# Two cross-attention layers, each with routed and shared expert feed-forward

A Trainium2 kernel in raw Bass, and a series of changes to it. Each change is traced through the code, then its result is given.

The kernel keeps 16 tiles of 128 tokens in `X` and runs two layers of attention against a 120-row context, followed by shared experts and routed experts. Routed rows go to the DRAM buffers `buf0` and `buf1`; a loop of `E0` = 64 expert tiles in layer 0 and `NTL` = 160 in layer 1 loads them back through the row ring `BX`. The tensor engine transposes the rows in `turn_rows` and multiplies by the expert weights, the vector engine copies `XT` and finds destinations and weights in `matches`, the scalar engine applies `Silu` and scales `YT`, and gpsimd scatters the layer-0 results back in `put_back`. Most other storage is a region of `R` that is reused over time. Hand-placed semaphores order the engines and DMAs; `Once` skips a wait whose count the queue has already seen.

## The inputs

The reference program's inputs, by name, type and shape:

~~~text
x: float32 [8, 256, 256]
ctx_1024: float32 [8, 120, 256]
mask_1x1xSxS2_ik0: int32 [1, 1, 256, 120]
L0_xattn_w_q: float32 [256, 256]
L0_xattn_w_k: float32 [256, 256]
L0_xattn_w_v: float32 [256, 256]
L0_xattn_w_o: float32 [256, 256]
L0_ffn_gate_w: float32 [256, 64]
L0_ffn_shared_gate_w: float32 [256, 1]
L0_ffn_shared_gate_up_w: float32 [256, 1024]
L0_ffn_shared_down_w: float32 [512, 256]
L0_ffn_expert_gate_up_w: float32 [64, 256, 256]
L0_ffn_expert_down_w: float32 [64, 128, 256]
L1_xattn_W_q: float32 [256, 256]
L1_xattn_b_q: float32 [256]
L1_xattn_W_k: float32 [256, 256]
L1_xattn_b_k: float32 [256]
L1_xattn_W_v: float32 [256, 256]
L1_xattn_b_v: float32 [256]
L1_xattn_W_o: float32 [256, 256]
L1_xattn_b_o: float32 [256]
L1_ffn_gate_weight: float32 [32, 256]
L1_ffn_gate_bias: float32 [32]
L1_ffn_w_gate: float32 [32, 256, 128]
L1_ffn_w_up: float32 [32, 256, 128]
L1_ffn_w_down: float32 [32, 128, 256]
L1_ffn_shared_w_gate: float32 [256, 128]
L1_ffn_shared_w_up: float32 [256, 128]
L1_ffn_shared_w_down: float32 [128, 256]
L1_ffn_anchor_w_gate: float32 [16, 256, 64]
L1_ffn_anchor_w_up: float32 [16, 256, 64]
L1_ffn_anchor_w_down: float32 [16, 64, 256]
~~~

## The kernel

This version passes the check below. Parts that the changes do not touch are left out, as marked.

~~~python
import numpy as np
import concourse.bass as bass
from concourse import mybir
from contextlib import ExitStack
F32 = mybir.dt.float32
I32 = mybir.dt.int32
U32 = mybir.dt.uint32
ALU = mybir.AluOpType
ACT = mybir.ActivationFunctionType
AX = mybir.AxisListType
P = 128
D = 256
NT = 16
NB = 8
SK = 120
H = 16
ROW = 280
E0 = 64
CAP = 128
R1 = 32
NA = 16
E1 = R1 + NA
T1 = 128
TA = 32
K0 = 8
K1 = 7
NEW = 22
EARLY = 3
BIG = 65536.0
SEG = 17
DUM = R1 * SEG
SEG_A = DUM + 1
DUM_A = SEG_A + NA * SEG
BIG1 = 131072.0
OFF = 30000.0
NEG = -3.0e38
EPS = 1e-5
NTL = T1 + TA
AHEAD, EVERY = 48, 4
NU = 2 * NT
LEAD = 9
NR = 33856
# ... lines 43 to 68 left out
def tile_order():
    order, anchors = list(range(AHEAD)), list(range(T1, NTL))
    for i in range(AHEAD, T1):
        order.append(i)
        if (i + 1 - AHEAD) % EVERY == 0:
            order.append(anchors.pop(0))
    return order + anchors
ORDER = tile_order()
ROUTED = ORDER.index(T1 - 1) + 1
FIRST_A = ORDER.index(T1)
class Once:
    def __init__(self, engine, sems):
        self.engine, self.sems, self.had = engine, sems, {}
    def wait_ge(self, name, n):
        if n > self.had.get(name, 0):
            self.engine.wait_ge(self.sems[name], n)
            self.had[name] = n
class Chain:
    def __init__(self, sem):
        self.sem, self.n = sem, 0
    def up(self):
        self.n += 1
        return self.sem, 1
WNAMES = ["wq0", "wk0", "wv0", "wo0", "wq1", "wk1", "wv1", "wo1"]
SIGNALS = (
    ["l_c", "l_ct", "l_mask", "l_wr0", "l_s0", "l_small", "out"]
    + [f"l_x{i}" for i in range(4)] + ["l_" + n for n in WNAMES]
    + [f"sc{i}" for i in range(6)] + ["z_b0", "z_y0", "z_dum"]
    + [f"ew{i}" for i in range(NEW // 2)] + [f"bx{i}" for i in range(4)] + [f"yt{i}" for i in range(3)]
    + [f"yl{i}" for i in range(3)] + [f"w1_{i}" for i in range(8)] + [f"wa_{i}" for i in range(4)]
    + ["pad_s", "pad_a", "pad_b"] + [f"yf{i}" for i in range(4)] + [f"ya{i}" for i in range(4)]
    + ["p_z", "p_va", "p_set", "p_y", "p_xc"]
    + ["s_kt", "s_tr", "s_q", "s_v", "s_s", "s_t", "s_o", "s_wo", "s_h2t", "s_rt", "s_ps"]
    + ["s_gu", "s_dn", "s_ta", "s_g", "s_t2", "s_y", "s_tot", "s_tab"]
    + ["a_own", "a_kt", "a_ln", "a_ht", "a_q", "a_ex", "a_pt", "a_rc", "a_ln2", "a_h2t", "a_d", "a_sig", "a_ew", "a_sco"]
    + ["a_ss", "a_sl", "a_at", "a_yt"]
    + ["dv", "d_ln", "d_h", "d_v", "d_cap", "d_mx", "d_pt", "d_cx", "d_x", "d_ln2", "d_hr", "d_lg", "d_sn", "d_sel", "d_ps"]
    + ["d_sum", "d_ri", "d_as", "d_add", "d_xt", "d_wc", "d_di", "d_ac", "d_kt", "d_bq", "d_xc", "d_tot", "d_pad", "d_cnt"]
    + ["d_tab", "d_te", "d_xf", "d_out"]
)
def build(nc, a, out):
    place = constants()[1]
    ncst = sum(n for _, n in place.values())
    buf0 = nc.dram_tensor("buf0", [E0 * P, ROW], F32)
    buf1 = nc.dram_tensor("buf1", [(DUM_A + 1) * P, ROW], F32)
    yb0 = nc.dram_tensor("yb0", [2048 * K0, D], F32)
    yb1 = nc.dram_tensor("yb1", [2048 * 6, D], F32)
    yba = nc.dram_tensor("yba", [2048, D], F32)
    x_d = a["x"].rearrange("b s d -> (b s) d").rearrange("(n p) d -> p n d", p=P)
    out_d = out.rearrange("b s d -> (b s) d").rearrange("(n p) d -> p n d", p=P)
    with ExitStack() as ctx:
        def sb(name, shape, dt=F32):
            return ctx.enter_context(nc.sbuf_tensor(name, shape, dt))
        PS = ctx.enter_context(nc.psum_tensor("PS", [P, 8, 512], F32))
        C = sb("C", [P, ncst])
        def cst(name):
            o, n = place[name]
            return C[:, o:o + n]
        ident, upper, ones = cst("ident"), cst("upper"), cst("ones")
        X = sb("X", [P, NT, D])
        H2T = sb("H2T", [P, 2, NT * P])
        WS1 = sb("WS1", [P, 768])
        BX = sb("BX", [P, 4, ROW])
        XT = sb("XT", [P, 3, 2, P])
        SL = sb("SL", [P, 2, P])
        AC = sb("AC", [P, 3, P])
        AT = sb("AT", [P, 2, P])
        YT = sb("YT", [P, 3, D])
        DF = sb("DF", [P, 4])
        WC = sb("WC", [P, 8])
        DI = sb("DI", [P, NTL], I32)
        TE = sb("TE", [P, NTL])
        TI = sb("TI", [P, NTL], I32)
        JK = sb("JK", [P, 2, 2, 8])
        SS_ = sb("SS_", [P, 2, 512])
        AS_ = sb("AS_", [P, 4, 512])
        BO = sb("BO", [1, D])
        BQK = sb("BQK", [P, 4])
        GB = sb("GB", [P, R1])
        WR1 = sb("WR1", [P, 2, R1])
        SIG = sb("SIG", [P, NT])
        ST = sb("ST", [P, 4, 2, 6])
        MV = sb("MV", [P, 4, 2, 2])
        NW = sb("NW", [P, 4, 2, 2])
        MX = sb("MX", [P, 3, 8])
        BKM = sb("BKM", [P, 2])
        T2_ = sb("T2_", [P, 4, 64])
        KEY = sb("KEY", [P, 4, 64])
        SUM = sb("SUM", [P, 2, 64])
        M8 = sb("M8", [P, 4, 8])
        G8 = sb("G8", [P, 4, 4, 8])
        GS = sb("GS", [P, 4, 16])
        R8 = sb("R8", [P, 4, 2, 8])
        IX = sb("IX", [P, 4, 8], U32)
# ... lines 163 to 165 left out
        RI = sb("RI", [P, 6, 8], I32)
        K8 = sb("K8", [P, 4, 8])
        Z = sb("Z", [P, ROW])
        TU = sb("TU", [P, NTL], I32)
        PAD = sb("PAD", [P, E1], I32)
        TOT = sb("TOT", [P, E1])
        TIL = sb("TIL", [P, E1])
        CUM = sb("CUM", [P, E1])
        CNT = sb("CNT", [P, 8])
        CMP = sb("CMP", [P, E1])
        CNTG = sb("CNTG", [P, 4, 4])
        R = sb("R", [P, NR])
        at = [0]
        def reg(n):
            at[0] += n
            return R[:, at[0] - n:at[0]]
        CT = reg(1920).rearrange("p (c n) -> p c n", c=2)
        for_l0 = at[0]
        CAPM = reg(2 * SK).rearrange("p (n k) -> p n k", n=2)
        MSK = reg(2 * SK).rearrange("p (n k) -> p n k", n=2).bitcast(I32)
        MF = reg(2 * SK).rearrange("p (n k) -> p n k", n=2)
        LG = reg(256).rearrange("p (s e) -> p s e", s=4)
# ... lines 188 to 190 left out
        YLA = reg(4096)
        KALL = reg(3840).rearrange("p (c b e k) -> p c b e k", c=2, b=NB, e=2)
        AW0R = reg(4 * 512)
        AW0 = AW0R.rearrange("p (w c n) -> p w c n", w=4, c=2)
        VAR = reg(NB * 512)
        VA = VAR.rearrange("p (b g e n) -> p b g e n", b=NB, g=8, e=2)
        VAQ = VAR.rearrange("p (b g q d) -> p b g q d", b=NB, g=8, q=4)
        YL = [YLA[:, 0:2048], YLA[:, 2048:4096], AW0R]
        lo = at[0]
        HH = reg(2 * 512).rearrange("p (s n d) -> p s n d", s=2, n=2)
        HT = reg(2 * 512).rearrange("p (s c t) -> p s c t", s=2, c=2)
        QT = reg(2 * 512).rearrange("p (s c t) -> p s c t", s=2, c=2)
        SM = reg(3 * 960).rearrange("p (s h k) -> p s h k", s=3, h=8)
        PT = reg(4 * 512).rearrange("p (s h t) -> p s h t", s=4, h=4)
        CXT = reg(2 * 256).rearrange("p (s c t) -> p s c t", s=2, c=2)
        RCT = reg(2 * 256).rearrange("p (s n) -> p s n", s=2)
        HR = reg(6 * ROW).rearrange("p (s n) -> p s n", s=6)
        BV = reg(D)
        RP = reg(256).rearrange("p (s e) -> p s e", s=4)
        SEL = reg(256).rearrange("p (s e) -> p s e", s=4)
        EQ = reg(12 * R1).rearrange("p (s n) -> p s n", s=2)
        T1_ = reg(256).rearrange("p (s e) -> p s e", s=4)
        SG0R = reg(2048)
        SG0 = SG0R.rearrange("p (c n) -> p c n", c=2)
        AW1 = SG0R.rearrange("p (w c n) -> p w c n", w=4, c=2)
        SD0 = reg(1024).rearrange("p (c n) -> p c n", c=4)
        assert at[0] <= NR
        ring_at = [for_l0 + 2048 + 768 * i if i < 13 else lo + 768 * (i - 13) for i in range(NEW)]
        EWR = [R[:, o:o + 768] for o in ring_at]
        late = lo + 768 * (NEW - 13)
        SG0L = R[:, late:late + 2048].rearrange("p (c n) -> p c n", c=2)
        SD0L = R[:, late + 2048:late + 3072].rearrange("p (c n) -> p c n", c=4)
        W1 = R[:, 0:24576].rearrange("p (e n) -> p e n", e=R1)
        WA = R[:, 24576:28672].rearrange("p (l n) -> p l n", l=NA)
        WD = R[0:64, 28672:32768].rearrange("p (l n) -> p l n", l=NA)
        YF = R[:, 0:NT * 1536].rearrange("p (s n) -> p s n", s=NT)
        YA = R[:, 24576:24576 + NT * D].rearrange("p (s n) -> p s n", s=NT)
        CM3 = SG0R[:, 0:E1 * 16].rearrange("p (e j) -> p e j", j=16)
        PADF = SG0R[:, E1 * 16:E1 * 17]
        sg1 = WS1[:, 0:256].rearrange("p (c n) -> p c n", c=2)
# ... lines 231 to 237 left out
        S = {name: ctx.enter_context(nc.semaphore(name)) for name in SIGNALS}
        def chunks(name):
            return a[name].rearrange("(c p) n -> p c n", p=P)
        def aw(l, i):
            return (AW1 if l else AW0)[:, i, :, :]
        def ps_scores(u, half):
            return PS[:, (2 * u + half) % 3, :].rearrange("p (h k) -> p h k", k=P)[:, :, 0:SK]
        spot = {}
        def misc(*key):
            return PS[:, spot[key], 0:256]
        def two(ap):
            return ap.rearrange("p (c t) -> p c t", c=2)
        def mm(e, out_, pairs):
            for i, (left, right) in enumerate(pairs):
                m = e.matmul(out_, left, right, start=(i == 0), stop=(i == len(pairs) - 1))
            return m
        def tr2(e, out_, src):
            e.transpose(out_[:, 0:128], src[:, 0:128], ident)
            return e.transpose(out_[:, 128:256], src[:, 128:256], ident)
        def pause(n):
            for _ in range(n):
                yield
        def step(active):
            for g in list(active):
                if next(g, "end") == "end":
                    active.remove(g)
        def width(i):
            return P if ORDER[i] < T1 else 64
        def scattered(w, l, n):
            if l or n >= 0:
                s = n % 6
                w.wait_ge(f"sc{s}", (n // 6 + 1) * 128 if l == 0 else (3 if s < 4 else 2) * 128 + (n // 6 + 1) * 112)
        def waits_x(w, l, n):
            if l == 0:
                w.wait_ge(f"l_x{n // 4}", 16)
            elif n in (0, 2):
                w.wait_ge("d_xc", n // 2 + 1)
            else:
                w.wait_ge("p_xc", 1 if n == 1 else n - 1)
# ... lines 277 to 295 left out
        def _(e):
            w = Once(e, S)
            def attention(l, behind, ready):
# ... lines 299 to 301 left out
                def bank(*key, sem, n):
                    b = turns.pop(0)
                    turns.append(b)
                    if b in reader:
                        w.wait_ge(*reader[b])
                    reader[b] = (sem, n)
                    spot[(l,) + key] = b
                    return PS[:, b, 0:256]
# ... lines 310 to 323 left out
                def values_out(b):
                    w.wait_ge(f"l_{WNAMES[4 * l + 2]}", 16)
                    m = bank("v", b, sem="d_v", n=8 * l + b + 1)
                    mm(e, m[0:SK, :], [(CT[:, k, b * SK:b * SK + SK], wv[:, k, :]) for k in range(2)]).then_inc(S["s_v"], 1)
# ... lines 328 to 445 left out
                def tables():
                    while NT - 1 not in done:
                        yield
                    w.wait_ge("d_sum", 33)
                    m = bank("tot", sem="d_tot", n=1)
                    mm(e, m[:, 0:E1], [(ones, SUM[:, 0, 0:E1])]).then_inc(S["s_tot"], 1)
                    yield from pause(8)
                    w.wait_ge("d_cnt", 4)
                    bank("tab", sem="d_tab", n=1)
                    m = PS[:, spot[1, "tab"], :]
# ... lines 456 to 461 left out
            def shared(l, nchunk, gate, up, down, ready, groups):
                k = nchunk * groups[0]
                for g in groups:
# ... lines 465 to 468 left out
                    if l == 0:
                        w.wait_ge("l_s0", 32 if g < EARLY else 64)
                        w.wait_ge("d_cap", 64)
                        w.wait_ge("a_pt", 64)
# ... lines 473 to 479 left out
                    for i in range(nchunk):
                        ws = k % 2
                        if k > 1:
                            w.wait_ge("d_as", 16 * l + k - 1)
                        mm(e, PS[:, 2 * ws, :], [(gate(c, i), rhs[c]) for c in range(2)])
                        mm(e, PS[:, 2 * ws + 1, :], [(up(c, i), rhs[c]) for c in range(2)]).then_inc(S["s_gu"], 1)
                        k += 1
                        yield from pause(6)
                    for j in range(4):
                        n, bk = 4 * g + j, (4, 6)[j % 2]
                        w.wait_ge("d_as", 16 * l + k)
                        if n > 1:
                            w.wait_ge("d_add", 16 * l + n - 1)
                        mm(e, PS[:, bk, 0:256],
                           [(AS_[:, (z0 + i) % 4, j * P:j * P + P], down(i)) for i in range(nchunk)]).then_inc(S["s_dn"], 1)
                        yield from pause(3)
            ready0 = set()
            attention(0, [shared(0, 4, lambda c, i: SG0[:, c, i * P:i * P + P],
                                 lambda c, i: SG0[:, c, 512 + i * P:512 + i * P + P], lambda i: SD0[:, i, :],
                                 ready0, range(EARLY))], ready0)
            def turn_rows(i):
                j = i if i < E0 else i - E0
                w.wait_ge(f"bx{j % 4}", 16 * ((0 if i < E0 else 16) + j // 4 + 1))
                if j > 1:
                    w.wait_ge("d_xt", i - 1)
                tr2(e, PS[:, j % 2, 0:256], BX[:, j % 4, 0:D]).then_inc(S["s_ta"], 1)
            w.wait_ge("d_as", 4 * EARLY)
            w.wait_ge("d_add", 4 * EARLY)
            w.wait_ge("d_lg", 16)
            w.wait_ge("d_ps", 16)
            for i in range(E0 + 3):
                if i < E0:
                    turn_rows(i)
                if 0 <= i - 1 < E0:
                    j = i - 1
                    s = j % NEW
                    w.wait_ge("d_xt", j + 1)
                    w.wait_ge(f"ew{s // 2}", 32 * (j // NEW + 1))
                    if j > 1:
                        w.wait_ge("d_ac", j - 1)
                    for o in range(2):
                        x = mm(e, PS[:, 2 + j % 2, o * P:o * P + P],
                               [(EWR[s][:, k * 256 + o * P:k * 256 + o * P + P], XT[:, j % 3, k, :]) for k in range(2)])
                    x.then_inc(S["s_g"], 1)
                if 0 <= i - 3 < E0:
                    j = i - 3
                    w.wait_ge("d_ac", j + 1)
                    if j > 1:
                        w.wait_ge("a_yt", j - 1)
                    e.matmul(PS[:, 4 + j % 2, 0:256], AC[:, j % 3, :], EWR[j % NEW][:, 512:768], start=True, stop=True).then_inc(
                        S["s_y"], 1)
            w.wait_ge("d_xt", E0)
            w.wait_ge("d_ac", E0)
            w.wait_ge("a_yt", E0)
            for _ in shared(0, 4, lambda c, i: SG0L[:, c, i * P:i * P + P],
# ... lines 535 to 540 left out
            w.wait_ge("d_tab", 1)
            w.wait_ge("d_add", 32)
            w.wait_ge("d_as", 20)
            w.wait_ge("a_sco", 16)
            w.wait_ge("d_cx", 32)
            regs = {}
            for i in range(NTL + 3):
# ... lines 548 to 550 left out
                if 0 <= i - 1 < NTL:
                    j, wd = i - 1, width(i - 1)
                    w.wait_ge("d_xt", E0 + j + 1)
                    if ORDER[j] < T1:
                        w.wait_ge(f"w1_{min(ORDER[j] // 4, 7)}", 16)
# ... lines 556 to 558 left out
                    if j > 1:
                        w.wait_ge("d_ac", E0 + j - 1)
                    src = W1 if ORDER[j] < T1 else WA
                    for k in range(2):
# ... lines 563 to 566 left out
                if 0 <= i - 2 < NTL:
                    j, wd = i - 2, width(i - 2)
                    w.wait_ge("d_ac", E0 + j + 1)
                    if j > 1:
                        w.wait_ge("a_at", j - 1)
# ... lines 572 to 581 left out
        def _(e):
            w = Once(e, S)
            def w_load(i):
                dst, src, sem = (AW1 if i > 3 else AW0)[:, i % 4, :, :], chunks(WNAMES[i]), S["l_" + WNAMES[i]]
                if i % 4 < 3:
                    e.dma_start(dst, src).then_inc(sem, 16)
                else:
                    e.dma_start(dst[:, 0, :], src[:, 0, :]).then_inc(sem, 16)
                    e.dma_start(dst[0:64, 1, :], src[64:P, 1, :]).then_inc(sem, 16)
                    e.dma_start(dst[64:P, 1, :], src[0:64, 1, :]).then_inc(sem, 16)
            def x_load(i):
                e.dma_start(X[:, 4 * i:4 * i + 4, :], x_d[:, 4 * i:4 * i + 4, :]).then_inc(S[f"l_x{i}"], 16)
# ... lines 594 to 612 left out
            def w1_load(g):
                es = slice(4 * g, 4 * g + 4)
                e.dma_start(W1[:, es, :], a["w1"][:, es, :]).then_inc(S[f"w1_{g}"], 16)
            def e0_load(i):
                s = i % NEW
                if 5 <= i < NEW:
                    w.wait_ge("s_s", 64)
                    w.wait_ge("s_o", 32)
                    w.wait_ge("s_wo", 16)
                if i >= NEW:
                    w.wait_ge("s_y", i - NEW + 1)
                e.dma_start(EWR[s], a["ew"][i]).then_inc(S[f"ew{s // 2}"], 16)
            for i in range(NEW):
                e0_load(i)
            def bx0_load(i):
                if i >= 4:
                    w.wait_ge("s_ta", i - 3)
                    w.wait_ge("d_wc", i - 3)
                e.dma_start(BX[:, i % 4, :], buf0[i * P:i * P + P, :]).then_inc(S[f"bx{i % 4}"], 16)
            for i in range(NT - 6, NT):
                scattered(w, 0, i)
            for i in range(4):
                bx0_load(i)
            w.wait_ge("s_dn", 4 * EARLY)
            for i in range(4, 8):
                w_load(i)
            e.dma_start(SG0L, chunks("sgu0")).then_inc(S["l_s0"], 16)
            e.dma_start(SD0L, chunks("sd0")).then_inc(S["l_s0"], 16)
            for i in range(E0 + 3):
                if i + 4 < E0:
                    bx0_load(i + 4)
                if 0 <= i - 3 and i - 3 + NEW < E0:
                    e0_load(i - 3 + NEW)
            def yl_loads():
                for s in range(3):
                    w.wait_ge(f"yt{s}", 16 * ((E0 - s + 2) // 3))
                for n in range(3):
                    e.dma_start(YL[n % 3], yv0[n * P:n * P + P, :]).then_inc(S[f"yl{n % 3}"], 16)
                for n in range(NT):
                    if n + 3 < NT:
                        waits_x(w, 1, n)
                        e.dma_start(YL[n % 3], yv0[(n + 3) * P:(n + 4) * P, :]).then_inc(S[f"yl{n % 3}"], 16)
                waits_x(w, 1, 0)
                waits_x(w, 1, 2)
                waits_x(w, 1, NT - 1)
                w.wait_ge("s_v", 16)
                for g in range(2):
                    w1_load(g)
# ... lines 661 to 666 left out
            def pad(x):
                w.wait_ge("d_pad", 1)
                r = e.value_load(PAD[0:1, x:x + 1], min_val=0, max_val=DUM_A * P)
                e.dma_start(buf1[bass.ds(r, P), :], Z[:, :]).then_inc(S["pad_s"], 16)
            for x in range(0, 16, 2):
                pad(x)
            def bx1_load(i):
                w.wait_ge("d_tab", 1)
                r = e.value_load(TU[0:1, ORDER[i]:ORDER[i] + 1], min_val=0, max_val=DUM_A)
                if i == 0:
                    for n in range(NT - 6, NT):
                        scattered(w, 1, n)
                    w.wait_ge("z_dum", 32)
                if i < 16:
                    w.wait_ge("pad_s", 16 * 8)
                    w.wait_ge("pad_a", 16 * 8)
                elif i == 16:
                    w.wait_ge("pad_s", 16 * 16)
                    w.wait_ge("pad_b", 16 * 8)
                elif i == FIRST_A:
                    w.wait_ge("pad_s", 16 * 32)
                if i >= 4:
                    w.wait_ge("s_ta", E0 + i - 3)
                    w.wait_ge("d_wc", E0 + i - 3)
                else:
                    w.wait_ge("s_ta", E0)
                    w.wait_ge("d_wc", E0)
                e.dma_start(BX[:, i % 4, :], buf1t[bass.ds(r, 1), :, :].rearrange("a p r -> (a p) r")).then_inc(
                    S[f"bx{i % 4}"], 16)
            def yf_load(n):
                if n == 0:
                    w.wait_ge("s_y", E0 + ROUTED)
                    for s in range(3):
                        w.wait_ge(f"yt{s}", 16 * ((E0 + ROUTED - s + 2) // 3))
                e.dma_start(YF[:, 2 * n:2 * n + 2, :], yv1p[:, 2 * n:2 * n + 2, :]).then_inc(S[f"yf{n % 4}"], 16)
            for i in range(4):
                bx1_load(i)
            for i in range(NTL + 3):
                if i < 8:
                    pad(16 + 2 * i)
                if i + 4 < NTL:
                    bx1_load(i + 4)
                if 10 <= i < 26:
                    pad(22 + i)
                n = i - ROUTED - 3
                if 0 <= n < NB:
                    if n >= 4:
                        w.wait_ge("d_xf", 2 * (n - 3))
                    yf_load(n)
            w.wait_ge("s_y", E0 + NTL)
            for s in range(3):
                w.wait_ge(f"yt{s}", 16 * ((E0 + NTL - s + 2) // 3))
            for g in range(4):
                e.dma_start(YA[:, 4 * g:4 * g + 4, :], yva[:, 4 * g:4 * g + 4, :]).then_inc(S[f"ya{g}"], 16)
        @block.gpsimd
        def _(e):
# ... lines 723 to 728 left out
            def scatter(l, n):
                w.wait_ge("d_ri", 16 * l + n + 1)
                w.wait_ge("a_d", 16 * l + n + 1)
                if l == 0:
# ... lines 733 to 742 left out
            def main(u, slot):
                at_now[:] = [u, slot]
            def keep_pace(l):
                u, slot = at_now
                if 0 <= u < NU:
                    if l == 0:
                        w.wait_ge(("d_cap", "d_cap", "d_mx", "d_mx", "a_ex", "a_ex")[slot], 2 * u + (1, 2, 1, 2, 2, 2)[slot])
                    else:
                        w.wait_ge(("d_mx", "a_ex", "d_mx", "a_ex", "a_ex", "a_ex")[slot], 64 + 2 * u + (1, 1, 2, 2, 2, 2)[slot])
            def finish_of(l):
                def finish(n, active):
                    yield from pause(53 if l else 57)
                    yield from scatter(l, n)
                return finish
            def nothing(*_):
                yield
            sweep(0, main, nothing, finish_of(0), None, [])
            def put_back(i, yb, bound):
                w.wait_ge("a_yt", i + 1)
                w.wait_ge("d_di", i + 1)
                j = i if i < E0 else i - E0
                e.indirect_dma_start(
                    out=yb[:, :], out_offset=bass.IndirectOffsetOnAxis(ap=DI[:, j:j + 1].bitcast(U32), axis=0),
                    in_=YT[:, i % 3, :], in_offset=None, bounds_check=bound, oob_is_err=False).then_inc(S[f"yt{i % 3}"], 16)
            w.wait_ge("z_y0", 16 * 16)
            for i in range(E0):
                put_back(i, yb0, 2048 * K0 - 1)
            def y_add():
                for n in range(NT):
                    if n not in (0, 2):
# ... lines 773 to 778 left out
                        w.wait_ge("p_y", py.n)
                        w.wait_ge("d_add", 16 if n >= 4 * EARLY else 4 * EARLY)
                        e.tensor_tensor(X[:, n, :], X[:, n, :], yl[:, 0:256], ALU.add).then_inc(S["p_xc"], 1)
                    yield from pause(7)
# ... lines 783 to 788 left out
        def _(e):
# ... lines 790 to 799 left out
            def clear_one():
                if cleared[0] < len(places):
                    flat, r0 = places[cleared[0]]
                    cleared[0] += 1
                    wd = flat.shape[2]
                    e.dma_start(flat[:, r0:r0 + 8, :], Z[:, 0:wd].unsqueeze(1).broadcast_to([P, 8, wd])).then_inc(
                        S["z_b0" if cleared[0] <= 8 else "z_y0"], 16)
# ... lines 807 to 819 left out
                def rstd(s, m, sem):
                    ve, rs = NW[:, s, 0, 0:m], NW[:, s, 1, 0:m]
                    e.activation(ve, ve, ACT.Ln).then_inc(*own.up())
                    w.wait_ge("a_own", own.n)
                    e.activation(rs, ve, ACT.Exp, scale=-0.5).then_inc(S[sem], 1)
# ... lines 825 to 848 left out
                def exps(u, half):
                    z = u % 3
                    src = SM[:, z, 4 * half:4 * half + 4, :] if l == 0 else ps_scores(u, half)
                    w.wait_ge("d_mx", 64 * l + 2 * u + half + 1)
                    if l and u > 2:
                        w.wait_ge("s_t", 64 + 2 * (u - 3) + half + 1)
                    for i in range(4):
                        h = 4 * half + i
                        x = e.activation(SM[:, z, h, :], src[:, i, :], ACT.Exp, bias=MX[:, z, h:h + 1])
                    x.then_inc(S["a_ex"], 1)
                def turned(u, half):
                    r = 2 * (u % 2) + half
                    w.wait_ge("s_t", 64 * l + 2 * u + half + 1)
                    if u > 1:
                        w.wait_ge("s_o", 32 * l + u - 1)
                    e.copy(PT[0:SK, r, :, :], PS[0:SK, 3 + half, :].rearrange("p (h t) -> p h t", h=4)).then_inc(S["a_pt"], 1)
                def rest(n):
                    s = n % 2
                    w.wait_ge("s_o", 32 * l + 2 * n + 2)
                    if n > 1:
                        w.wait_ge("d_cx", 16 * l + n - 1)
                    e.activation(RCT[:, s, :], PS[:, 6, 256:512], ACT.Ln).then_inc(*own.up())
                    w.wait_ge("a_own", own.n)
                    e.activation(RCT[:, s, :], RCT[:, s, :], ACT.Exp, scale=-1.0).then_inc(S["a_rc"], 1)
# ... lines 873 to 917 left out
            def shared(l, nchunk, ready, groups):
                k = nchunk * groups[0]
                for g in groups:
                    while any(4 * g + j not in ready for j in range(4)):
                        yield
                    for i in range(nchunk):
# ... lines 924 to 926 left out
                        if k > 1:
                            w.wait_ge("d_as", (0, 16)[l] + k - 1)
                        e.activation(SS_[:, ws, :], PS[:, 2 * ws, :], ACT.Silu).then_inc(S["a_ss"], 1)
                        k += 1
# ... lines 931 to 936 left out
            def yt_out(i):
                j = i if i < E0 else i - E0
                w.wait_ge("s_y", i + 1)
                w.wait_ge("d_wc", i + 1)
                if i > 2:
                    w.wait_ge(f"yt{i % 3}", 16 * (i // 3))
                e.activation(YT[:, i % 3, :], PS[:, 4 + j % 2, 0:256], ACT.Copy, scale=WC[:, j % 8:j % 8 + 1]).then_inc(
                    S["a_yt"], 1)
            for i in range(E0 + 3):
                if 0 <= i - 1 < E0:
                    j = i - 1
                    w.wait_ge("s_g", j + 1)
                    if j > 1:
                        w.wait_ge("d_ac", j - 1)
                    e.activation(SL[:, j % 2, :], PS[:, 2 + j % 2, 0:P], ACT.Silu).then_inc(S["a_sl"], 1)
                if 0 <= i - 3 < E0:
                    yt_out(i - 3)
            for _ in shared(0, 4, ready0, range(EARLY, 4)):
                pass
            e.preload_act_table_set("natural_log_exp_and_others")
            ready1 = set()
            attention(1, None, [shared(1, 1, ready1, range(4))], ready1)
            def pad(x):
                w.wait_ge("d_pad", 1)
                r = e.value_load(PAD[0:1, x:x + 1], min_val=0, max_val=DUM_A * P)
                e.dma_start(buf1[bass.ds(r, P), :], Z[:, :]).then_inc(S["pad_a" if x < 16 else "pad_b"], 16)
            def w1_load(g):
                es = slice(4 * g, 4 * g + 4)
                e.dma_start(W1[:, es, :], a["w1"][:, es, :]).then_inc(S[f"w1_{g}"], 16)
            def wa_load(g):
                ls = slice(4 * g, 4 * g + 4)
                e.dma_start(WA[:, ls, :], a["wa"][:, ls, :]).then_inc(S[f"wa_{g}"], 16)
                e.dma_start(WD[:, ls, :], a["wd"][:, ls, :]).then_inc(S[f"wa_{g}"], 16)
            w.wait_ge("s_wo", 32)
            for x in range(1, 32, 2):
                pad(x)
            w.wait_ge("d_tab", 1)
            w.wait_ge("d_ri", 32)
            for i in range(NTL + 3):
                if i in (0, 3):
# ... lines 977 to 979 left out
                if 0 <= i - 1 < NTL:
                    j, wd = i - 1, width(i - 1)
                    w.wait_ge("s_g", E0 + j + 1)
                    if j > 1:
                        w.wait_ge("d_ac", E0 + j - 1)
                    e.activation(SL[:, j % 2, 0:wd], PS[:, 2 + j % 2, 0:wd], ACT.Silu).then_inc(S["a_sl"], 1)
                if 0 <= i - 2 < NTL:
# ... lines 987 to 998 left out
        def _(e):
# ... lines 1000 to 1009 left out
            def attention(l, route, rows, first, behind, ready, xc):
                for half in range(2):
                    w.wait_ge("s_kt", 4 * l + half + 3)
                    src = PS[:, 2 + half, 0:480].rearrange("p (b k) -> p b k", b=4)
                    for side in range(2):
                        dst, keep = KALL[:, 1, 4 * half:4 * half + 4, side, :], cst("side")[:, side:side + 1]
                        if l == 0:
                            e.tensor_scalar(dst, src, keep, None, ALU.mult).then_inc(S["d_kt"], 1)
                        else:
                            e.tensor_scalar(dst, src, BQK[:, 3:4], keep, ALU.add, ALU.mult).then_inc(S["d_kt"], 1)
                def values_in(b):
                    m = misc(l, "v", b)[0:SK, :].rearrange("p (g e d) -> p g e d", g=8, e=2)
# ... lines 1022 to 1063 left out
                def cap(u, half):
                    n, z = u // 2, u % 3
                    w.wait_ge("s_s", 2 * u + half + 1)
                    if u > 2:
                        w.wait_ge("s_t", 2 * (u - 3) + half + 1)
                    e.scalar_tensor_tensor(
                        out=SM[:, z, 4 * half:4 * half + 4, :], in0=ps_scores(u, half), scalar=-1.0e9,
                        in1=CAPM[:, n % 2, :].unsqueeze(1).broadcast_to([P, 4, SK]),
                        op0=ALU.max, op1=ALU.min).then_inc(S["d_cap"], 1)
# ... lines 1073 to 1082 left out
                def turned(u):
                    w.wait_ge("s_t", 64 + 2 * u + 2)
                    if u > 1:
                        w.wait_ge("s_o", 32 + u - 1)
                    e.tensor_copy(PT[0:SK, 2 * (u % 2) + 1, :, :], PS[0:SK, 4, :].rearrange("p (h t) -> p h t", h=4)).then_inc(
                        S["d_pt"], 1)
                def divide(n):
                    s = n % 2
                    w.wait_ge("a_rc", 16 * l + n + 1)
                    w.wait_ge("s_o", 32 * l + 2 * n + 2)
                    if n > 1:
                        w.wait_ge("s_wo", 16 * l + n - 1)
                    e.tensor_tensor(CXT[:, s, :, :], two(PS[:, 6, 0:256]), two(RCT[:, s, :]), ALU.mult).then_inc(S["d_cx"], 1)
# ... lines 1096 to 1149 left out
            def route0(n):
# ... lines 1151 to 1158 left out
                w.wait_ge("dv", t)
                e.max(M8[:, s, :], LG[:, s, :]).then_inc(*dv.up())
                t = dv.n
                yield
# ... lines 1163 to 1185 left out
            def rows0(n):
                s, k = n % 4, n % 2
                PO = misc(0, "ps", n)[:, 0:64]
# ... lines 1189 to 1192 left out
                if n:
                    w.wait_ge("d_sum", n)
                w.wait_ge("d_sel", n + 1)
                e.tensor_tensor(SUM[:, 1 - k, :], SUM[:, k, :], SEL[:, s, :], ALU.add).then_inc(S["d_sum"], 1)
                yield
                w.wait_ge("d_ps", n + 1)
# ... lines 1199 to 1201 left out
                w.wait_ge("dv", t)
                e.max(K8[:, s, :], KEY[:, s, :]).then_inc(*dv.up())
                t = dv.n
                yield
                w.wait_ge("dv", t)
                e.tensor_scalar(RI[:, n % 6, :], K8[:, s, :], -1.0, BIG, ALU.mult, ALU.add).then_inc(S["d_ri"], 1)
            def add0(n, bank):
                e.scalar_tensor_tensor(out=X[:, n, :], in0=PS[:, bank, 0:256], scalar=SIG[:, n:n + 1], in1=X[:, n, :],
                                       op0=ALU.mult, op1=ALU.add).then_inc(S["d_add"], 1)
            ready0 = set()
            w.wait_ge("p_set", 1)
            w.wait_ge("l_c", 16)
            attention(0, route0, rows0, None, [shared(0, 4, ready0, add0, range(EARLY))], ready0, None)
            w.wait_ge("l_small", 128)
            e.tensor_scalar(BKM[:, :], cst("side"), BQK[:, 2:3], None, ALU.mult).then_inc(S["d_bq"], 1)
            e.tensor_scalar(BQK[:, 0:2], BQK[:, 0:2], 0.25, None, ALU.mult).then_inc(S["d_bq"], 1)
            w.wait_ge("s_ps", 16)
            w.wait_ge("d_sum", 16)
            e.memset(SUM[:, :, :], 0.0).then_inc(S["d_sum"], 1)
            def matches(i, scalar):
                j = i if i < E0 else i - E0
                ids, dd, ww = (BX[:, j % 4, o:o + 8] for o in (256, 264, 272))
                e.scalar_tensor_tensor(out=JK[:, j % 2, 0, :], in0=ids, scalar=scalar, in1=dd, op0=ALU.is_equal, op1=ALU.mult,
                                       accum_out=DF[:, j % 4:j % 4 + 1]).then_inc(*dv.up())
                t = dv.n
                if j > 7:
                    w.wait_ge("a_yt", i - 7)
                e.scalar_tensor_tensor(out=JK[:, j % 2, 1, :], in0=ids, scalar=scalar, in1=ww, op0=ALU.is_equal, op1=ALU.mult,
                                       accum_out=WC[:, j % 8:j % 8 + 1]).then_inc(S["d_wc"], 1)
                w.wait_ge("dv", t)
                e.tensor_scalar(DI[:, j:j + 1], DF[:, j % 4:j % 4 + 1], OFF, None, ALU.add).then_inc(S["d_di"], 1)
            def xt_copy(i):
                j = i if i < E0 else i - E0
                w.wait_ge("s_ta", i + 1)
                if j > 2:
                    w.wait_ge("s_g", i - 2)
                e.tensor_copy(XT[:, j % 3, :, :], two(PS[:, j % 2, 0:256])).then_inc(S["d_xt"], 1)
            w.wait_ge("z_y0", 16 * 16)
            w.wait_ge("z_b0", 16 * 8)
            for i in range(E0 + 3):
                if i < E0:
                    xt_copy(i)
                    w.wait_ge(f"bx{i % 4}", 16 * (i // 4 + 1))
                    matches(i, float(i))
                if 0 <= i - 1 < E0:
                    j = i - 1
                    w.wait_ge("a_sl", j + 1)
                    if j > 2:
                        w.wait_ge("s_y", j - 2)
                    e.tensor_tensor(AC[:, j % 3, :], SL[:, j % 2, :], PS[:, 2 + j % 2, P:2 * P], ALU.mult).then_inc(S["d_ac"], 1)
            w.wait_ge("s_y", E0)
            xc = set()
            def y_add():
                for n in range(NT):
                    if n in (0, 2):
# ... lines 1257 to 1262 left out
                        w.wait_ge("dv", dv.n)
                        w.wait_ge("d_add", 4 * EARLY)
                        e.tensor_tensor(X[:, n, :], X[:, n, :], yl[:, 0:256], ALU.add).then_inc(S["d_xc"], 1)
                    xc.add(n)
                    yield from pause(7)
            def route1(n):
# ... lines 1269 to 1289 left out
                for g in range(4):
                    e.max(G8[:, s, g, :], scb[:, 8 * g:8 * g + 8]).then_inc(*dv.up())
                t = dv.n
                yield
# ... lines 1294 to 1298 left out
                w.wait_ge("dv", t)
                e.max(M8[:, s, :], gs).then_inc(*dv.up())
                t = dv.n
                yield
# ... lines 1303 to 1384 left out
            def totals():
                w.wait_ge("s_tot", 1)
                e.tensor_copy(TOT[:, :], misc(1, "tot")[:, 0:E1]).then_inc(S["d_tot"], 1)
                w.wait_ge("d_tot", 1)
                w.wait_ge("s_wo", 32)
                e.tensor_tensor(PADF[:, :], TOT[:, :], cst("nb1"), ALU.subtract).then_inc(*dv.up())
                w.wait_ge("dv", dv.n)
                e.tensor_scalar(PAD[:, :], PADF[:, :], BIG1, None, ALU.add).then_inc(S["d_pad"], 1)
            def rows1(n):
# ... lines 1394 to 1396 left out
                PO = misc(1, "ps", n)[:, 0:E1]
# ... lines 1398 to 1404 left out
                w.wait_ge("dv", t)
                e.max(K8[:, s, :], KEY[:, s, 0:E1]).then_inc(*dv.up())
                t = dv.n
                yield
                w.wait_ge("dv", t)
                e.tensor_scalar(RI[:, n % 6, :], K8[:, s, :], -1.0, BIG1, ALU.mult, ALU.add).then_inc(S["d_ri"], 1)
                pos_done.add(n)
            def add1(n, bank):
                e.tensor_tensor(X[:, n, :], PS[:, bank, 0:256], X[:, n, :], ALU.add).then_inc(S["d_add"], 1)
            def tables():
                while NT - 1 not in pos_done:
# ... lines 1416 to 1428 left out
                w.wait_ge("dv", dv.n)
                w.wait_ge("d_pad", 1)
                part = cst("part")
                for i, (es, top, lowest, dummy) in enumerate(two_):
# ... lines 1433 to 1438 left out
                for i, (es, top, lowest, dummy) in enumerate(two_):
# ... lines 1440 to 1443 left out
                    w.wait_ge("dv", dv.n)
                    e.tensor_scalar(c[:, 2:3], c[:, 2:3], float(dummy), None, ALU.min).then_inc(S["d_cnt"], 1)
                    e.tensor_scalar(c[:, 3:4], c[:, 0:1], float(top), None, ALU.min).then_inc(S["d_cnt"], 1)
                    yield
                w.wait_ge("s_tab", 1)
                m = PS[:, spot[1, "tab"], :]
                e.tensor_copy(TI[:, :], m[:, 0:NTL]).then_inc(*dv.up())
                e.tensor_copy(TE[:, 0:T1], m[:, 0:T1]).then_inc(*dv.up())
                e.tensor_scalar(TE[:, T1:NTL], m[:, T1:NTL], float(R1), None, ALU.add).then_inc(*dv.up())
                e.tensor_copy(TU[:, :], m[:, NTL:2 * NTL]).then_inc(S["d_tab"], 1)
            combine = y_add()
            for _ in shared(0, 4, ready0, add0, range(EARLY, 4)):
# ... lines 1456 to 1458 left out
            def yf_add(n):
                yl = YF[:, n, :]
                w.wait_ge(f"yf{n // 2 % 4}", 16 * (n // 8 + 1))
                e.tensor_tensor(yl[:, 0:768], yl[:, 0:768], yl[:, 768:1536], ALU.add).then_inc(*dv.up())
                t = dv.n
                w.wait_ge("dv", t)
                w.wait_ge("d_add", 32)
                e.tensor_tensor(X[:, n, :], X[:, n, :], yl[:, 512:768], ALU.add).then_inc(*dv.up())
                e.tensor_tensor(yl[:, 0:256], yl[:, 0:256], yl[:, 256:512], ALU.add).then_inc(*dv.up())
                w.wait_ge("dv", dv.n)
                e.tensor_tensor(X[:, n, :], X[:, n, :], yl[:, 0:256], ALU.add).then_inc(S["d_xf"], 1)
            w.wait_ge("d_tab", 1)
            for i in range(NTL + 3):
                if i < NTL:
                    xt_copy(E0 + i)
                    w.wait_ge(f"bx{i % 4}", 16 * (16 + i // 4 + 1))
                    matches(E0 + i, TE[:, ORDER[i]:ORDER[i] + 1])
                if 0 <= i - 1 < NTL:
                    j, wd = i - 1, width(i - 1)
                    w.wait_ge("a_sl", E0 + j + 1)
                    if j > 1:
                        w.wait_ge("s_t2", j - 1)
                    e.tensor_tensor(AC[:, j % 2, 0:wd], SL[:, j % 2, 0:wd], PS[:, 2 + j % 2, wd:2 * wd], ALU.mult).then_inc(
                        S["d_ac"], 1)
                if ROUTED + 6 <= i:
# ... lines 1484 to 1486 left out
            for g in range(4):
                ns = slice(4 * g, 4 * g + 4)
                w.wait_ge(f"ya{g}", 16)
                w.wait_ge("d_xf", 4 * g + 4)
                e.tensor_tensor(X[:, ns, :], X[:, ns, :], YA[:, ns, :], ALU.add).then_inc(S["d_out"], 1)
def by_partition(gate, up, down=None):
    n = gate.shape[0]
    both = np.stack([gate.reshape(n, 2, P, -1), up.reshape(n, 2, P, -1)], 3)
    a = both.transpose(2, 0, 1, 3, 4).reshape(P, n, -1)
    return a if down is None else np.concatenate([a, down.transpose(1, 0, 2)], 2)
def kernel(**inputs):
# ... lines 1498 to 1524 left out
    for name, v in arrays.items():
        v = np.ascontiguousarray(v)
        feed["in_" + name] = v
        args[name] = nc.dram_tensor("in_" + name, v.shape, mybir.dt.from_np(v.dtype), kind="ExternalInput").ap()
    out = nc.dram_tensor("out_0", (NB, 256, D), F32, kind="ExternalOutput").ap()
# ... lines 1530 to 1533 left out
~~~

## The check

Each version is built for the chip and then run in the instruction-level simulator with its race detector on. The run must end, and the outputs must be finite and agree with the reference within bounds. A version can fail by a data race (a PSUM bank conflict among them), a semaphore race, a deadlock, NaN or inf, wrong values, a read of memory that it has not written, or a refusal by the build. The simulator fills memory that was never written with NaN and refuses most reads of bytes that still belong to an earlier tile.

## Change 1, to the kernel above

This one passes the check and is taken as given; a later change starts from it.

~~~diff
--- before.py
+++ after.py
@@ -103,7 +103,7 @@
     + ["a_own", "a_kt", "a_ln", "a_ht", "a_q", "a_ex", "a_pt", "a_rc", "a_ln2", "a_h2t", "a_d", "a_sig", "a_ew", "a_sco"]
     + ["a_ss", "a_sl", "a_at", "a_yt"]
     + ["dv", "d_ln", "d_h", "d_v", "d_cap", "d_mx", "d_pt", "d_cx", "d_x", "d_ln2", "d_hr", "d_lg", "d_sn", "d_sel", "d_ps"]
-    + ["d_sum", "d_ri", "d_as", "d_add", "d_xt", "d_wc", "d_di", "d_ac", "d_kt", "d_bq", "d_xc", "d_tot", "d_pad", "d_cnt"]
+    + ["d_sum", "d_ri", "d_as", "d_add", "d_xt", "d_wc", "d_di", "d_ac", "d_va", "d_kt", "d_bq", "d_xc", "d_tot", "d_pad", "d_cnt"]
     + ["d_tab", "d_te", "d_xf", "d_out"]
 )
 def build(nc, a, out):
~~~

## Change 2, to the kernel above

~~~diff
--- before.py
+++ after.py
@@ -26,6 +26,7 @@
 K1 = 7
 NEW = 22
 EARLY = 3
+NBX = 7
 BIG = 65536.0
 SEG = 17
 DUM = R1 * SEG
@@ -94,7 +95,7 @@
     ["l_c", "l_ct", "l_mask", "l_wr0", "l_s0", "l_small", "out"]
     + [f"l_x{i}" for i in range(4)] + ["l_" + n for n in WNAMES]
     + [f"sc{i}" for i in range(6)] + ["z_b0", "z_y0", "z_dum"]
-    + [f"ew{i}" for i in range(NEW // 2)] + [f"bx{i}" for i in range(4)] + [f"yt{i}" for i in range(3)]
+    + [f"ew{i}" for i in range(NEW // 2)] + [f"bx{i}" for i in range(NBX)] + [f"yt{i}" for i in range(3)]
     + [f"yl{i}" for i in range(3)] + [f"w1_{i}" for i in range(8)] + [f"wa_{i}" for i in range(4)]
     + ["pad_s", "pad_a", "pad_b"] + [f"yf{i}" for i in range(4)] + [f"ya{i}" for i in range(4)]
     + ["p_z", "p_va", "p_set", "p_y", "p_xc"]
@@ -218,6 +219,7 @@
         ring_at = [for_l0 + 2048 + 768 * i if i < 13 else lo + 768 * (i - 13) for i in range(NEW)]
         EWR = [R[:, o:o + 768] for o in ring_at]
         late = lo + 768 * (NEW - 13)
+        BXS = [BX[:, i, :] for i in range(4)] + [R[:, NR - ROW * i:NR - ROW * i + ROW] for i in (3, 2, 1)]
         SG0L = R[:, late:late + 2048].rearrange("p (c n) -> p c n", c=2)
         SD0L = R[:, late + 2048:late + 3072].rearrange("p (c n) -> p c n", c=4)
         W1 = R[:, 0:24576].rearrange("p (e n) -> p e n", e=R1)
@@ -499,10 +501,10 @@
                                  ready0, range(EARLY))], ready0)
             def turn_rows(i):
                 j = i if i < E0 else i - E0
-                w.wait_ge(f"bx{j % 4}", 16 * ((0 if i < E0 else 16) + j // 4 + 1))
+                w.wait_ge(f"bx{i % NBX}", 16 * (i // NBX + 1))
                 if j > 1:
                     w.wait_ge("d_xt", i - 1)
-                tr2(e, PS[:, j % 2, 0:256], BX[:, j % 4, 0:D]).then_inc(S["s_ta"], 1)
+                tr2(e, PS[:, j % 2, 0:256], BXS[i % NBX][:, 0:D]).then_inc(S["s_ta"], 1)
             w.wait_ge("d_as", 4 * EARLY)
             w.wait_ge("d_add", 4 * EARLY)
             w.wait_ge("d_lg", 16)
@@ -634,13 +636,15 @@
             for i in range(4):
                 bx0_load(i)
             w.wait_ge("s_dn", 4 * EARLY)
+            for i in range(4, NBX):
+                bx0_load(i)
             for i in range(4, 8):
                 w_load(i)
             e.dma_start(SG0L, chunks("sgu0")).then_inc(S["l_s0"], 16)
             e.dma_start(SD0L, chunks("sd0")).then_inc(S["l_s0"], 16)
             for i in range(E0 + 3):
-                if i + 4 < E0:
-                    bx0_load(i + 4)
+                if i + NBX < E0:
+                    bx0_load(i + NBX)
                 if 0 <= i - 3 and i - 3 + NEW < E0:
                     e0_load(i - 3 + NEW)
             def yl_loads():
@@ -685,27 +689,24 @@
                     w.wait_ge("pad_b", 16 * 8)
                 elif i == FIRST_A:
                     w.wait_ge("pad_s", 16 * 32)
-                if i >= 4:
-                    w.wait_ge("s_ta", E0 + i - 3)
-                    w.wait_ge("d_wc", E0 + i - 3)
-                else:
-                    w.wait_ge("s_ta", E0)
-                    w.wait_ge("d_wc", E0)
-                e.dma_start(BX[:, i % 4, :], buf1t[bass.ds(r, 1), :, :].rearrange("a p r -> (a p) r")).then_inc(
-                    S[f"bx{i % 4}"], 16)
+                w.wait_ge("s_ta", E0 + max(0, i - NBX + 1))
+                w.wait_ge("d_wc", E0 + max(0, i - NBX + 1))
+                g = E0 + i
+                e.dma_start(BXS[g % NBX], buf1t[bass.ds(r, 1), :, :].rearrange("a p r -> (a p) r")).then_inc(
+                    S[f"bx{g % NBX}"], 16)
             def yf_load(n):
                 if n == 0:
                     w.wait_ge("s_y", E0 + ROUTED)
                     for s in range(3):
                         w.wait_ge(f"yt{s}", 16 * ((E0 + ROUTED - s + 2) // 3))
                 e.dma_start(YF[:, 2 * n:2 * n + 2, :], yv1p[:, 2 * n:2 * n + 2, :]).then_inc(S[f"yf{n % 4}"], 16)
-            for i in range(4):
+            for i in range(NBX):
                 bx1_load(i)
             for i in range(NTL + 3):
                 if i < 8:
                     pad(16 + 2 * i)
-                if i + 4 < NTL:
-                    bx1_load(i + 4)
+                if i + NBX < NTL:
+                    bx1_load(i + NBX)
                 if 10 <= i < 26:
                     pad(22 + i)
                 n = i - ROUTED - 3
@@ -1220,7 +1221,7 @@
             e.memset(SUM[:, :, :], 0.0).then_inc(S["d_sum"], 1)
             def matches(i, scalar):
                 j = i if i < E0 else i - E0
-                ids, dd, ww = (BX[:, j % 4, o:o + 8] for o in (256, 264, 272))
+                ids, dd, ww = (BXS[i % NBX][:, o:o + 8] for o in (256, 264, 272))
                 e.scalar_tensor_tensor(out=JK[:, j % 2, 0, :], in0=ids, scalar=scalar, in1=dd, op0=ALU.is_equal, op1=ALU.mult,
                                        accum_out=DF[:, j % 4:j % 4 + 1]).then_inc(*dv.up())
                 t = dv.n
@@ -1241,7 +1242,7 @@
             for i in range(E0 + 3):
                 if i < E0:
                     xt_copy(i)
-                    w.wait_ge(f"bx{i % 4}", 16 * (i // 4 + 1))
+                    w.wait_ge(f"bx{i % NBX}", 16 * (i // NBX + 1))
                     matches(i, float(i))
                 if 0 <= i - 1 < E0:
                     j = i - 1
@@ -1471,7 +1472,7 @@
             for i in range(NTL + 3):
                 if i < NTL:
                     xt_copy(E0 + i)
-                    w.wait_ge(f"bx{i % 4}", 16 * (16 + i // 4 + 1))
+                    w.wait_ge(f"bx{(E0 + i) % NBX}", 16 * ((E0 + i) // NBX + 1))
                     matches(E0 + i, TE[:, ORDER[i]:ORDER[i] + 1])
                 if 0 <= i - 1 < NTL:
                     j, wd = i - 1, width(i - 1)
~~~

The change introduces a seven-slot ring `BXS`, three slots at the end of `R`, re-indexes `turn_rows`, `matches` and `bx1_load` by `NBX`, and issues loads seven tiles ahead. Two things are to be checked: whether the columns of `R` behind the three added slots hold no live data when written, and whether `bx0_load` fills the slot and raises the semaphore that its readers use.

The three added slots are columns 33016 to 33856 of `R`. `SD0` is the last `reg` call, takes 1024 columns and ends within `NR`, so earlier regions end by 32832, and `WD` ends at 32768. Of the printed regions only `SD0` can lie underneath. Just `bx1_load` writes these slots, after `s_ta` reaches `E0`, when the tensor queue is past the groups that read `SD0`. This place holds.

`bx0_load` is unedited: it fills `BX[:, i % 4, :]` and increments `bx{i % 4}`, so tile 4 raises `bx0`. `turn_rows(4)` waits for `bx4` at 16. `turn_rows` of tiles 0 to 3 bring `s_ta` to 4, which lets the loading queue through `bx0_load(7)`; `bx0_load(8)` needs 5. The fifth increment belongs to `turn_rows(4)`, behind its `bx4` wait. Only `bx1_load` raises `bx4`, first for `g` = 67, and it is queued behind `bx0_load(8)`. The circle is closed.

A second fault, reading `BXS[4]` while tile 4's rows went to `BX` slot 0, sits behind that same wait and is never reached.

Verdict: it deadlocks.

Result: the version deadlocked.

~~~text
DeadlockException: Deadlock detected!
simulate(): machine quiescent with 9 timeline(s) still parked — deadlock:
  Core 0: SP waits for PE, PE waits for SP.
  Core 0: SP is stuck at I-10113 (EventSemaphore, just before kernel.py:633): s_ta (Sem193) is 4 and must be >= 5. PE I-1632 (Matmult, kernel.py:258) would add 1, but comes 1 instruction after I-1631, where PE is stuck; 219 more instructions would add to it.
  Core 0: PE is stuck at I-1631 (Matmult, kernel.py:257): bx4 (Sem143) is 0 and must be >= 16. SP I-10587 (DMACopy, kernel.py:695) would add 16, but comes 243 instructions after I-10113, where SP is stuck; 22 more instructions would add to it.
[cut]
~~~

## Change 3, on top of change 1

~~~diff
--- before.py
+++ after.py
@@ -96,7 +96,7 @@
     + [f"sc{i}" for i in range(6)] + ["z_b0", "z_y0", "z_dum"]
     + [f"ew{i}" for i in range(NEW // 2)] + [f"bx{i}" for i in range(4)] + [f"yt{i}" for i in range(3)]
     + [f"yl{i}" for i in range(3)] + [f"w1_{i}" for i in range(8)] + [f"wa_{i}" for i in range(4)]
-    + ["pad_s", "pad_a", "pad_b"] + [f"yf{i}" for i in range(4)] + [f"ya{i}" for i in range(4)]
+    + ["pad_s", "pad_a"] + [f"yf{i}" for i in range(4)] + [f"ya{i}" for i in range(4)]
     + ["p_z", "p_va", "p_set", "p_y", "p_xc"]
     + ["s_kt", "s_tr", "s_q", "s_v", "s_s", "s_t", "s_o", "s_wo", "s_h2t", "s_rt", "s_ps"]
     + ["s_gu", "s_dn", "s_ta", "s_g", "s_t2", "s_y", "s_tot", "s_tab"]
@@ -682,7 +682,7 @@
                     w.wait_ge("pad_a", 16 * 8)
                 elif i == 16:
                     w.wait_ge("pad_s", 16 * 16)
-                    w.wait_ge("pad_b", 16 * 8)
+                    w.wait_ge("pad_a", 16 * 16)
                 elif i == FIRST_A:
                     w.wait_ge("pad_s", 16 * 32)
                 if i >= 4:
@@ -959,7 +959,7 @@
             def pad(x):
                 w.wait_ge("d_pad", 1)
                 r = e.value_load(PAD[0:1, x:x + 1], min_val=0, max_val=DUM_A * P)
-                e.dma_start(buf1[bass.ds(r, P), :], Z[:, :]).then_inc(S["pad_a" if x < 16 else "pad_b"], 16)
+                e.dma_start(buf1[bass.ds(r, P), :], Z[:, :]).then_inc(S["pad_a"], 16)
             def w1_load(g):
                 es = slice(4 * g, 4 * g + 4)
                 e.dma_start(W1[:, es, :], a["w1"][:, es, :]).then_inc(S[f"w1_{g}"], 16)
~~~

The change removes the semaphore `pad_b`, so all sixteen `pad` stores of the scalar queue increment `pad_a`, and `bx1_load` waits for 256 on it at tile 16. Two things are to be checked: whether `pad_a` at 128 proves that the eight stores with `x < 16` have landed, and whether `pad_a` at 256 covers every store that `pad_b` stood for.

The scalar queue runs `for x in range(1, 32, 2): pad(x)`: eight stores with `x < 16`, then eight more, each now adding 16 to `pad_a`. `pad` waits only for `d_pad` at 1, so nothing holds the ninth store until the first eight have landed. The Trainium skill, "DMA: Bandwidth & Descriptors", says that each participating DMA engine posts its own increment and that completion is not FIFO per issuing engine. Seven of the first eight stores plus the ninth make 8 × 16 = 128 while one early store is still on its way. `w.wait_ge("pad_a", 16 * 8)` in `bx1_load` can therefore be met by different sets of stores, and it does not prove that the eight it stands for are in `buf1`.

At tile 16 the wait is `16 * 16` = 256, and sixteen stores of 16 add exactly 256. It passes only when all have landed, including the eight that `pad_b` counted, so this place holds.

The 128 wait guards the first loads from `buf1t`, which on a chip can fetch rows whose padding has not been written.

Verdict: it fails with a semaphore race.

Result: the version failed with a semaphore race.

~~~text
SemaphoreRace: SP (I-10540) waits for semaphore $162 pad_a >= 128, which can be met by Activation (I-17683) (incremented it to 16), Activation (I-17697) (incremented it to 32), Activation (I-17711) (incremented it to 48), Activation (I-17725) (incremented it to 64), Activation (I-17739) (incremented it to 80), Activation (I-17753) (incremented it to 96), Activation (I-17767) (incremented it to 112), Activation (I-17781) (incremented it to 128) and also by Activation (I-17711) (incremented it to 48), Activation (I-17725) (incremented it to 64), Activation (I-17739) (incremented it to 80), Activation (I-17753) (incremented it to 96), Activation (I-17767) (incremented it to 112), Activation (I-17781) (incremented it to 128), Activation (I-17795) (incremented it to 144), Activation (I-17809) (incremented it to 160): on hardware the wait may pass after either.
~~~

## Change 4, to the kernel above

This one passes the check and is taken as given; later changes start from it.

~~~diff
--- before.py
+++ after.py
@@ -26,6 +26,7 @@
 K1 = 7
 NEW = 22
 EARLY = 3
+NBX = 7
 BIG = 65536.0
 SEG = 17
 DUM = R1 * SEG
@@ -94,7 +95,7 @@
     ["l_c", "l_ct", "l_mask", "l_wr0", "l_s0", "l_small", "out"]
     + [f"l_x{i}" for i in range(4)] + ["l_" + n for n in WNAMES]
     + [f"sc{i}" for i in range(6)] + ["z_b0", "z_y0", "z_dum"]
-    + [f"ew{i}" for i in range(NEW // 2)] + [f"bx{i}" for i in range(4)] + [f"yt{i}" for i in range(3)]
+    + [f"ew{i}" for i in range(NEW // 2)] + [f"bx{i}" for i in range(NBX)] + [f"yt{i}" for i in range(3)]
     + [f"yl{i}" for i in range(3)] + [f"w1_{i}" for i in range(8)] + [f"wa_{i}" for i in range(4)]
     + ["pad_s", "pad_a", "pad_b"] + [f"yf{i}" for i in range(4)] + [f"ya{i}" for i in range(4)]
     + ["p_z", "p_va", "p_set", "p_y", "p_xc"]
@@ -218,6 +219,7 @@
         ring_at = [for_l0 + 2048 + 768 * i if i < 13 else lo + 768 * (i - 13) for i in range(NEW)]
         EWR = [R[:, o:o + 768] for o in ring_at]
         late = lo + 768 * (NEW - 13)
+        BXS = [BX[:, i, :] for i in range(4)] + [R[:, NR - ROW * i:NR - ROW * i + ROW] for i in (3, 2, 1)]
         SG0L = R[:, late:late + 2048].rearrange("p (c n) -> p c n", c=2)
         SD0L = R[:, late + 2048:late + 3072].rearrange("p (c n) -> p c n", c=4)
         W1 = R[:, 0:24576].rearrange("p (e n) -> p e n", e=R1)
@@ -499,10 +501,10 @@
                                  ready0, range(EARLY))], ready0)
             def turn_rows(i):
                 j = i if i < E0 else i - E0
-                w.wait_ge(f"bx{j % 4}", 16 * ((0 if i < E0 else 16) + j // 4 + 1))
+                w.wait_ge(f"bx{i % NBX}", 16 * (i // NBX + 1))
                 if j > 1:
                     w.wait_ge("d_xt", i - 1)
-                tr2(e, PS[:, j % 2, 0:256], BX[:, j % 4, 0:D]).then_inc(S["s_ta"], 1)
+                tr2(e, PS[:, j % 2, 0:256], BXS[i % NBX][:, 0:D]).then_inc(S["s_ta"], 1)
             w.wait_ge("d_as", 4 * EARLY)
             w.wait_ge("d_add", 4 * EARLY)
             w.wait_ge("d_lg", 16)
@@ -625,10 +627,12 @@
             for i in range(NEW):
                 e0_load(i)
             def bx0_load(i):
-                if i >= 4:
-                    w.wait_ge("s_ta", i - 3)
-                    w.wait_ge("d_wc", i - 3)
-                e.dma_start(BX[:, i % 4, :], buf0[i * P:i * P + P, :]).then_inc(S[f"bx{i % 4}"], 16)
+                if i >= NBX:
+                    w.wait_ge("s_ta", i - NBX + 1)
+                    w.wait_ge("d_wc", i - NBX + 1)
+                elif i >= 4:
+                    w.wait_ge("s_dn", 4 * EARLY)
+                e.dma_start(BXS[i % NBX], buf0[i * P:i * P + P, :]).then_inc(S[f"bx{i % NBX}"], 16)
             for i in range(NT - 6, NT):
                 scattered(w, 0, i)
             for i in range(4):
@@ -685,27 +689,24 @@
                     w.wait_ge("pad_b", 16 * 8)
                 elif i == FIRST_A:
                     w.wait_ge("pad_s", 16 * 32)
-                if i >= 4:
-                    w.wait_ge("s_ta", E0 + i - 3)
-                    w.wait_ge("d_wc", E0 + i - 3)
-                else:
-                    w.wait_ge("s_ta", E0)
-                    w.wait_ge("d_wc", E0)
-                e.dma_start(BX[:, i % 4, :], buf1t[bass.ds(r, 1), :, :].rearrange("a p r -> (a p) r")).then_inc(
-                    S[f"bx{i % 4}"], 16)
+                w.wait_ge("s_ta", E0 + max(0, i - NBX + 1))
+                w.wait_ge("d_wc", E0 + max(0, i - NBX + 1))
+                g = E0 + i
+                e.dma_start(BXS[g % NBX], buf1t[bass.ds(r, 1), :, :].rearrange("a p r -> (a p) r")).then_inc(
+                    S[f"bx{g % NBX}"], 16)
             def yf_load(n):
                 if n == 0:
                     w.wait_ge("s_y", E0 + ROUTED)
                     for s in range(3):
                         w.wait_ge(f"yt{s}", 16 * ((E0 + ROUTED - s + 2) // 3))
                 e.dma_start(YF[:, 2 * n:2 * n + 2, :], yv1p[:, 2 * n:2 * n + 2, :]).then_inc(S[f"yf{n % 4}"], 16)
-            for i in range(4):
+            for i in range(NBX):
                 bx1_load(i)
             for i in range(NTL + 3):
                 if i < 8:
                     pad(16 + 2 * i)
-                if i + 4 < NTL:
-                    bx1_load(i + 4)
+                if i + NBX < NTL:
+                    bx1_load(i + NBX)
                 if 10 <= i < 26:
                     pad(22 + i)
                 n = i - ROUTED - 3
@@ -1220,7 +1221,7 @@
             e.memset(SUM[:, :, :], 0.0).then_inc(S["d_sum"], 1)
             def matches(i, scalar):
                 j = i if i < E0 else i - E0
-                ids, dd, ww = (BX[:, j % 4, o:o + 8] for o in (256, 264, 272))
+                ids, dd, ww = (BXS[i % NBX][:, o:o + 8] for o in (256, 264, 272))
                 e.scalar_tensor_tensor(out=JK[:, j % 2, 0, :], in0=ids, scalar=scalar, in1=dd, op0=ALU.is_equal, op1=ALU.mult,
                                        accum_out=DF[:, j % 4:j % 4 + 1]).then_inc(*dv.up())
                 t = dv.n
@@ -1241,7 +1242,7 @@
             for i in range(E0 + 3):
                 if i < E0:
                     xt_copy(i)
-                    w.wait_ge(f"bx{i % 4}", 16 * (i // 4 + 1))
+                    w.wait_ge(f"bx{i % NBX}", 16 * (i // NBX + 1))
                     matches(i, float(i))
                 if 0 <= i - 1 < E0:
                     j = i - 1
@@ -1471,7 +1472,7 @@
             for i in range(NTL + 3):
                 if i < NTL:
                     xt_copy(E0 + i)
-                    w.wait_ge(f"bx{i % 4}", 16 * (16 + i // 4 + 1))
+                    w.wait_ge(f"bx{(E0 + i) % NBX}", 16 * ((E0 + i) // NBX + 1))
                     matches(E0 + i, TE[:, ORDER[i]:ORDER[i] + 1])
                 if 0 <= i - 1 < NTL:
                     j, wd = i - 1, width(i - 1)
~~~

## Change 5, on top of change 4

~~~diff
--- before.py
+++ after.py
@@ -638,13 +638,15 @@
             for i in range(4):
                 bx0_load(i)
             w.wait_ge("s_dn", 4 * EARLY)
+            for i in range(4, NBX):
+                bx0_load(i)
             for i in range(4, 8):
                 w_load(i)
             e.dma_start(SG0L, chunks("sgu0")).then_inc(S["l_s0"], 16)
             e.dma_start(SD0L, chunks("sd0")).then_inc(S["l_s0"], 16)
             for i in range(E0 + 3):
-                if i + 4 < E0:
-                    bx0_load(i + 4)
+                if i + NBX < E0:
+                    bx0_load(i + NBX)
                 if 0 <= i - 3 and i - 3 + NEW < E0:
                     e0_load(i - 3 + NEW)
             def yl_loads():
~~~

The change issues `bx0_load` for tiles 4 to 6 right after the `s_dn` wait, ahead of the layer-1 weight loads, and makes the later loop load `NBX` tiles ahead. Two things are to be checked: whether every `s_ta` and `d_wc` wait in `bx0_load` can be met by work needing nothing queued behind it, and whether each `BXS` slot is free when its load is issued.

Tiles 4 to 6 take the `elif` branch of `bx0_load`, whose only wait is `s_dn` at 12, already seen by this queue one line earlier. The weight loads behind them are therefore not held. In iteration `i`, `bx0_load(i + NBX)` asks for `s_ta` and `d_wc` at `i + 1`, the work of tile `i`. Rows up to tile `i + 6` are already issued. To reach `turn_rows(i)` the tensor queue needs weights of tile `i - 2` and, as two slots share an `ew` semaphore, its partner; the weights of the first 22 tiles precede the loop and later ones follow 19 ahead. `e0_load(i - 3 + NEW)` asks for `s_y` at `i - 2`, which needs rows and weights no later than tile `i`. The vector queue reaches `matches(i)` after the product of tile `i - 2` and `a_yt` at `i - 7`, work of earlier tiles. Nothing queued behind a wait is needed to meet it.

Of the printed regions, slots 4 to 6 can overlap only `SD0`, whose last reads precede `s_dn` at 12. From tile 7 on, tile `t` replaces tile `t - 7`, and the waits at `t - 6` cover both its transpose and its `matches` reads. Loads 0 to 3, 4 to 6 and 7 to 63 supply all 64 tiles.

Verdict: it passes the check.

Result: the version passed the check.
